# A change to a kernel

A Trainium2 kernel in raw Bass. Each change is traced through the code before it is run; then its result is given, and at the end why.

## The inputs

From the reference program:

~~~python
kernel_name = 'mk_gnn_ffn_d1_gnn_r8_b8a4d5'
~~~

The reference program's inputs, by name, type and shape:

~~~text
x: float32 [1250, 768]
src: int32 [41250]
dst: int32 [41250]
L0_gnn_W1: float32 [768, 768]
L0_gnn_att_src1: float32 [768]
L0_gnn_att_dst1: float32 [768]
L0_gnn_b1: float32 [768]
L0_gnn_W2: float32 [768, 768]
L0_gnn_att_src2: float32 [768]
L0_gnn_att_dst2: float32 [768]
L0_gnn_b2: float32 [768]
L0_ffn_Wqkv: float32 [768, 2304]
L0_ffn_Wproj: float32 [768, 768]
L0_ffn_Wrouter: float32 [768, 8]
L0_ffn_W1: float32 [8, 768, 384]
L0_ffn_W2: float32 [8, 384, 768]
L0_ffn_ln1_g: float32 [768]
L0_ffn_ln1_b: float32 [768]
L0_ffn_ln2_g: float32 [768]
L0_ffn_ln2_b: float32 [768]
~~~

## The kernel

This version passes the check below. Parts that the changes do not touch are left out, as marked.

~~~python
import numpy as np
import concourse.bass as bass
from concourse import mybir
from contextlib import ExitStack
N = 1250
P = 125
T = N // P
D = 768
KD = D // 128
HALF = D // 2
EDGES = 41250
H = 12
# ... lines 13 to 21 left out
NG = N // GQ
# ... lines 23 to 25 left out
BANK = 512
S = 128
TILES = (2 * N + NE * (S - 1)) // S
# ... lines 29 to 43 left out
PACK = -(-N // 3)
# ... lines 45 to 67 left out
        self.eng, self.sem, self.base, self.turn, self.n = eng, sem, 0, 0, 0
    def did(self, ins):
        ins.then_inc(self.sem, 1)
        self.n += 1
# ... lines 72 to 74 left out
        self.base, self.n, self.turn, self.per = self.base + self.n, 0, i * per, per
# ... lines 76 to 78 left out
def build(nc, x, src, dst, gw1, gas1, gad1, gb1, gw2, gas2, gad2, gb2,
# ... lines 80 to 85 left out
    hid_d = nc.dram_tensor("hid_d", (N, D), f32).ap()
    xa_d = nc.dram_tensor("xa_d", (N, D), f32).ap()
    xn_d = nc.dram_tensor("xn_d", (N, D), f32).ap()
    xg_d = nc.dram_tensor("xg_d", (N, ROW), f32).ap()
    base = (nc.sbuf_base + 63) // 64 * 64
    top = [0]
    def put(name, shape, dt, at=None):
# ... lines 93 to 116 left out
    far = put("far", [P, FARS, N], bf16)
    esb = put("esb", [P, N], f32)
    LAT = top[0]
    lg2 = put("lg2", [P, 2, N], f32)
    cand = put("cand", [P, N], bf16)
# ... lines 122 to 124 left out
    assert top[0] <= FREE + 2 * 4 * KD * N + 32
    top[0] = FREE + 2 * (4 * KD * N + 16)
# ... lines 127 to 139 left out
    pthi = put("pthi", [P, 2, N], f32r, at=WAT)
    ptlo = put("ptlo", [P, 2, N], f32r, at=put.end)
    diag1 = put("diag1", [P, N], f32, at=WAT)
# ... lines 143 to 181 left out
    xthi = put("xthi", [128, KD, N], f32r, at=XT)
    xtlo = put("xtlo", [128, KD, N], f32r, at=put.end)
    VAT = put.end
    val = put("val", [P, H // 2, T, 128], f32, at=VAT)
    HEADS = put.end
    outt = put("outt", [128, H // 2, T * 128], f32, at=VAT)
    qst = put("qst", [128, 2, N], f32r, at=HEADS)
    q2 = put("q2", [128, 2, N], f32r, at=put.end)
    kst = put("kst", [128, 2, N], f32r, at=put.end)
    k2 = put("k2", [128, 2, N], f32r, at=put.end)
    raw = put("raw", [128, 2, N], f32, at=put.end)
# ... lines 193 to 200 left out
    zt = put("zt", [128, N], f32, at=put.end)
# ... lines 202 to 235 left out
    both = put("both", [P, T, NE], f32, at=put.end)
# ... lines 237 to 279 left out
    with ctx:
        ps = ctx.enter_context(nc.psum_tensor("ps", [128, 8 * BANK], f32))
        sems = {}
        def sem(name):
            if name not in sems:
                sems[name] = ctx.enter_context(nc.semaphore(name))
            return sems[name]
        def bank(b, rows=128, cols=BANK):
            return ps[0:rows, b * BANK:b * BANK + cols]
        def two(b, rows, cols):
            return ps[0:rows, b * BANK:(b + 2) * BANK].rearrange("p (a c) -> p a c", a=2)[:, :, 0:cols]
# ... lines 291 to 318 left out
        def split_act(act, n, stage, hi, chunks=range(KD)):
            for k in chunks:
                act.wait_ge(sem(f"w_in{k % 2}"), 16 * (KD // 2 * n + k // 2 + 1))
                act.activation(hi[:, k, :], stage[:, k % 2, :], ACT.Copy).then_inc(sem("w_hi"), 1)
# ... lines 323 to 327 left out
        def transposes2(pe, t):
# ... lines 329 to 334 left out
            for k in range(KD):
                at = k // 3 * BANK + k % 3 * P
                last = pe.transpose(ps[:, at:at + P], hin[:, u, k * 128:(k + 1) * 128], ident[0:P, 0:P])
# ... lines 338 to 357 left out
        def higher2(act, t):
            act.wait_ge(sem("tile_raw"), T + t + 3)
            act.wait_ge(sem("tile_y"), T + t + 1)
            act.activation(halves(txhi2[:, t % 2, :]), two(0, 128, 3 * P), ACT.Copy).then_inc(sem("tile_hi"), 1)
        def result2(act, t):
            act.wait_ge(sem("tile_y"), T + t + 3)
            act.wait_ge(sem("agg_sum"), T + 2)
            act.activation(halves(hhi[:, t, :]), two(4 + 2 * (t % 2), P, HALF), ACT.Copy).then_inc(sem("tile_yhi"), 1)
# ... lines 366 to 402 left out
        def broadcast2_pe(pe):
# ... lines 404 to 408 left out
            pe.matmul(bank(3, P, 125), ones[:, 0:P], diag1[:, 1125:N], start=True, stop=True)\
                .then_inc(sem("agg_esb_raw"), 1)
        def broadcast2_act(act):
            act.wait_ge(sem("agg_esb_raw"), 3)
            act.activation(halves(esb[:, 0:1000]), two(0, P, 500), ACT.Copy).then_inc(sem("agg_esb"), 1)
            act.activation(esb[:, 1000:1125], bank(2, P, 125), ACT.Copy).then_inc(sem("agg_esb"), 1)
            act.wait_ge(sem("agg_esb_raw"), 4)
            act.activation(esb[:, 1125:N], bank(3, P, 125), ACT.Copy).then_inc(sem("agg_esb"), 1)
# ... lines 417 to 424 left out
        def v_turn(pe, t):
# ... lines 426 to 430 left out
            for k in range(KD):
                at = (t % 2 * 2 + k // 3) * BANK + k % 3 * P
                last = pe.transpose(ps[:, at:at + P], vtin[:, t % 3, k * 128:(k + 1) * 128], ident[0:P, 0:P])
# ... lines 434 to 449 left out
        def v_higher(act, t):
            act.wait_ge(sem("tile_raw"), 2 * T + t + 3)
            act.activation(xthi[:, :, t * P:(t + 1) * P].rearrange("p (a k) c -> p a k c", a=2),
                           two(t % 2 * 2, 128, 3 * P).rearrange("p a (k c) -> p a k c", k=3), ACT.Copy).then_inc(sem("tile_hi"), 1)
        def v_out(act, t):
            act.wait_ge(sem("tile_y"), 2 * T + t + 3)
            act.activation(val[:, :, t, :].rearrange("p (a r) c -> p a r c", a=2),
                           two(4 + 2 * (t % 2), P, HALF).rearrange("p a (r c) -> p a r c", c=128), ACT.Copy)\
# ... lines 458 to 487 left out
        def turned(pe, n, t, u):
            pe.wait_ge(sem("agg_w"), t + (T * n + 1))
            pe.wait_ge(sem("agg_lo"), t + (T * n + 1))
            for s in range(T):
                at = (s // 4) * BANK + s % 4 * P
                last = pe.transpose(ps[0:P, at:at + P], lg2[:, u, s * P:(s + 1) * P], ident[0:P, 0:P])
# ... lines 494 to 504 left out
        def agg_pe(pe, n):
            def sums(t, u, steps=range(2 * T)):
                for i in steps:
# ... lines 508 to 519 left out
        def nine_act(act):
            act.wait_ge(sem("agg_esb_raw"), 1)
            act.activation(halves(esb[:, 0:1000]), two(4, P, 500), ACT.Copy).then_inc(sem("agg_esb"), 1)
            act.activation(esb[:, 1000:1125], bank(0, P, 125), ACT.Copy).then_inc(sem("agg_esb"), 1)
        def last_act(act):
            act.wait_ge(sem("agg_esb_raw"), 2)
            act.activation(esb[:, 1125:N], bank(1, P, 125), ACT.Copy).then_inc(sem("agg_esb"), 1)
# ... lines 527 to 533 left out
        def higher(act, n, t):
            act.wait_ge(sem("agg_raw"), t + (T * n + 3))
            act.wait_ge(sem("agg_sum"), t + (T * n + 1))
            act.activation(halves(pthi[:, t % 2, 0:1000]), two(0, P, 500), ACT.Copy).then_inc(sem("agg_hi"), 1)
            act.activation(pthi[:, t % 2, 1000:N], bank(2, P, 250), ACT.Copy).then_inc(sem("agg_hi"), 1)
        def distant(act, n, t):
# ... lines 540 to 543 left out
            act.activation(far[:, t % FARS, :], cnt[:, t, 0:N], ACT.Relu, scale=-FAR, bias=viol[0:P, 2:3]).then_inc(sem("far_ready"), 1)
# ... lines 545 to 565 left out
            dve.wait_ge(sem("far_ready"), T * n + t + 1)
            order.did(dve.tensor_tensor_reduce(cand[:, :], esb[:, :], far[:, t % FARS, :], 1.0, -FAR, ALU.subtract, ALU.max,
                                               zsum[:, t % 2, 2:3]))
        def shift_sum(dve, order, n, t):
            order.wait()
            order.did(dve.tensor_scalar(zsum[:, t % 2, 3:4], zsum[:, t % 2, 2:3], ed[:, t:t + 1], -1.0, ALU.add, ALU.mult))
        def shift(dve, order, n, t):
            order.wait()
            dve.scalar_tensor_tensor(zsum[:, t % 2, 0:1], zsum[:, t % 2, 3:4], SLOPE, zsum[:, t % 2, 3:4], ALU.mult, ALU.min)\
                .then_inc(sem("agg_m"), 1)
        def leaky(dve, n, t):
            dve.wait_ge(sem("agg_sl"), t + (T * n + 1))
            dve.scalar_tensor_tensor(lg2[:, t % 2, :], esb[:, :], ed[:, t:t + 1], lg2[:, t % 2, :], ALU.add, ALU.max)\
                .then_inc(sem("agg_l"), 1)
        def weigh(dve, n, t):
            dve.wait_ge(sem("agg_e"), t + (T * n + 1))
            dve.scalar_tensor_tensor(lg2[:, t % 2, :], lg2[:, t % 2, :], 1.0, cnt[:, t, 0:N], ALU.mult, ALU.mult,
                                     accum_out=wsum[:, t:t + 1]).then_inc(sem("agg_w"), 1)
        def lower(dve, n, t):
            dve.wait_ge(sem("agg_hi"), 2 * t + (2 * T * n + 2))
            dve.tensor_tensor(halves(ptlo[:, t % 2, 0:1000]), two(0, P, 500), halves(pthi[:, t % 2, 0:1000]).bitcast(f32), ALU.subtract)
            dve.tensor_tensor(ptlo[:, t % 2, 1000:N], bank(2, P, 250), pthi[:, t % 2, 1000:N].bitcast(f32), ALU.subtract)\
                .then_inc(sem("agg_lo"), 1)
        def ending(dve, order, n, t, finish):
            order.did(dve.reciprocal(zsum[:, t % 2, 5:6], wsum[:, t:t + 1]))
            dve.wait_ge(sem("agg_sum"), t + (T * n + 3))
            order.wait()
            finish(t, t % 2)
        def agg_dve(dve, order, n, before, finish, after):
            def maximum(t):
                far_max(dve, order, n, t)
                shift_sum(dve, order, n, t)
                shift(dve, order, n, t)
            def step(k):
                if k == 0:
                    lower(dve, n, 0)
                if k + 1 < T:
                    weigh(dve, n, k + 1)
                if 0 < k < T:
                    lower(dve, n, k)
                before(k)
                if 0 <= k - 2 < T:
                    ending(dve, order, n, k - 2, finish)
                if k + 2 < T:
                    leaky(dve, n, k + 2)
                after(k)
                if k + 3 < T:
                    maximum(k + 3)
            maximum(0)
            leaky(dve, n, 0)
            maximum(1)
            weigh(dve, n, 0)
            leaky(dve, n, 1)
            maximum(2)
            dve.wait_ge(sem("agg_w"), T * n + 1)
            for k in range(T + 3):
                step(k)
            dve.wait_ge(sem("agg_w"), T * (n + 1))
        PV0 = UNITS + RING
        PAIR = 2 * UNITS
        ROUGH_AT = ((3, 5, 7, 9, 11, 13, 15, 17, 19, 21), (6, 8, 10, 12, 14, 16, 17, 19, 21, 22))
        OUT_AT = ((9, 13, 19, 23), (8, 14, 19, 23))
        MAXIMA_AT = (23, 23)
        SET_M_AT = (23, 23)
# ... lines 630 to 636 stand in the diff
        def by_pool(j):
            return j % 5 in (0, 2, 4)
        def wait_lo(eng, p, e, j):
            n = UNITS * e + j
            pool = by_pool(j)
            each = sum(by_pool(k) == pool for k in range(PAIR))
            count = sum(by_pool(k) == pool for k in range(n + 1)) - sum(by_pool(k) == pool for k in range(n + 1, 0))
            eng.wait_ge(sem("pr_lo_pool" if pool else "pr_lo"), each * p + (count + 3))
        def attention_pe(pe):
            pe.sem_inc(sem("pv"), PV0)
            def project(p, between=None, ahead=None):
                pe.wait_ge(sem("wq_lo"), p + 2)
                if not isinstance(p, int):
                    pe.wait_ge(sem("m_set"), 4 * p)
                for m in range(2):
                    for c, (at, n) in enumerate(CHUNKS):
                        if m:
                            pe.wait_ge(sem("raw_set"), 6 * p + c + 1)
                            if c == 2 and ahead:
                                ahead()
                        for k in range(KD):
                            last = three(pe, bank(c, 128, n), wqhi[:, m, k, :], wqlo[:, m, k, :],
                                         xthi[:, k, at:at + n], xtlo[:, k, at:at + n], k == 0, k == KD - 1)
                        last.then_inc(sem("qk_raw"), 1)
                        if m == c == 0 and between:
# ... lines 662 to 668 stand in the diff
                    if e == 1:
# ... lines 670 to 678 stand in the diff
                for t in range(T):
                    at = (t // 4) * BANK + t % 4 * P
                    last = pe.transpose(ps[0:1, at:at + P], mcol[:, e, t:t + 1], ident[0:P, 0:P])
                last.then_inc(sem("m_raw"), 1)
            def scores(p, e, j):
                g, kp = j // 5, j % 5
                b, ago = place(e, j)
                pe.wait_ge(sem("exp"), PAIR * p + (UNITS * e + j - ago + 1 + 3))
                for z in range(2):
                    kt = 2 * kp + z
                    o = ps[0:P, (3 + b) * BANK + z * GQ:(3 + b) * BANK + (z + 1) * GQ]
                    pe.matmul(o, kst[:, e, kt * P:(kt + 1) * P], qst[:, e, g * GQ:(g + 1) * GQ],
                              start=True, stop=False)
                    last = pe.matmul(o, k2[:, e, kt * P:(kt + 1) * P], q2[:, e, g * GQ:(g + 1) * GQ],
                                     start=False, stop=True)
                last.then_inc(sem("st"), 1)
            def weighted(p, e, j):
                g, kp = j // 5, j % 5
                r = (UNITS * e + j) % RING
                wait_lo(pe, p, e, j)
                if kp == 0:
                    pe.wait_ge(sem("o_row"), 2 * NG * p + (NG * e + g + 1))
                    if not (isinstance(p, int) and p == H // 2 - 1 and NG * e + g >= NG + 2):
                        pe.wait_ge(sem("o_part"), 2 * NG * p + (NG * e + g + 1))
                if j == 0:
                    pe.wait_ge(sem("v_set"), 2 * p + e + 1)
                b = (6 + (NG * e + g) % 2) * BANK
                for z in range(2):
                    kt = 2 * kp + z
                    hi, lo = prhi[:, r, z * GQ:(z + 1) * GQ], prlo[:, r, z * GQ:(z + 1) * GQ]
                    pe.matmul(ps[:, b:b + GQ], vhi[:, e, kt, :], hi, start=kt == 0, stop=False)
                    pe.matmul(ps[0:HD, b:b + GQ], vlo[:, e, kt, :], hi, start=False, stop=False)
                    last = pe.matmul(ps[:, b:b + GQ], vhi[:, e, kt, :], lo, start=False, stop=kt == T - 1)
                last.then_inc(sem("pv"), 1)
            def start(p, e, between=lambda j: None):
                pe.wait_ge(sem("m_set"), 4 * p + (2 * e + 2))
                pe.wait_ge(sem("qk_split"), 2 * p + (e + 1))
                pe.wait_ge(sem("q2_set"), 2 * p + (e + 1))
                for j in range(LAG):
                    scores(p, e, j)
                    between(j)
            def head(p, e, other):
                for j in range(LAG, UNITS):
                    scores(p, e, j)
                    weighted(p, e, j - LAG)
                    if other is not None and j in ROUGH_AT[e]:
                        rough(*other, ROUGH_AT[e].index(j))
                    if other is not None and j == MAXIMA_AT[e]:
                        maxima(*other)
            def tail(p, e, js=range(UNITS - LAG, UNITS)):
                for j in js:
                    weighted(p, e, j)
            def pair(p, last):
                head(p, 0, (p, 1))
                if not last:
                    tail(p, 0, (UNITS - 3, UNITS - 2))
                    project(p + 1, lambda: tail(p, 0, (UNITS - 1,)), lambda: start(p, 1))
                    head(p, 1, (p + 1, 0))
                    start(p + 1, 0, lambda j: weighted(p, 1, UNITS - LAG + j))
                else:
                    start(p, 1, lambda j: weighted(p, 0, UNITS - LAG + j))
                    head(p, 1, None)
                    tail(p, 1)
            for i in range(T - 2):
                v_turn(pe, i + 1)
                v_half(pe, i // 2, i % 2)
            v_turn(pe, T - 1)
            v_half(pe, T // 2 - 1, 0)
            pe.wait_ge(sem("tile_lo"), 3 * T + 2)
            project(0)
            v_half(pe, T // 2 - 1, 1)
            for t in range(T):
                rough(0, 0, t)
                v_half(pe, (T + t) // 2, t % 2)
            maxima(0, 0)
            pe.wait_ge(sem("tile_yfree"), 3 * T + 2)
            start(0, 0)
            with pe.Fori(0, H // 2 - 1) as p:
                pair(p, False)
            pair(H // 2 - 1, True)
        def attention_act(act):
            def split_qk(p):
                act.wait_ge(sem("wq_in"), 32 * p + 32)
                if not isinstance(p, int) or p > 0:
                    act.wait_ge(sem("qk_raw"), 6 * p)
                act.activation(wqhi[:, :, :, :].rearrange("p m k c -> p (m k c)"),
                               wqst[:, :, :, :].rearrange("p m k c -> p (m k c)"), ACT.Copy).then_inc(sem("wq_hi"), 1)
            def set_raw(p, chunks=range(6)):
                if (not isinstance(p, int) or p > 0) and chunks[0] == 0:
                    act.wait_ge(sem("qk_split"), 2 * p)
                for j in chunks:
                    m, c = j // 3, j % 3
                    at, n = CHUNKS[c]
                    act.wait_ge(sem("qk_raw"), 6 * p + (j + 1))
                    act.activation(raw[:, m, at:at + n], bank(c, 128, n), ACT.Copy).then_inc(sem("raw_set"), 1)
            def set_k(p, e):
                r = 64 * e
                act.wait_ge(sem("raw_set"), 6 * p + 6)
                act.wait_ge(sem("q_hi"), 2 * p + e + 1)
# ... lines 778 to 786 stand in the diff
            def numerators(p, e, g):
                act.wait_ge(sem("pv"), PAIR * p + (UNITS * e + 5 * g + 5 + PV0))
                if e == g == 0:
                    act.wait_ge(sem("v_set"), 2 * p + 2)
                b = (6 + (NG * e + g) % 2) * BANK
                act.activation(outt[64 * e:64 * e + HD, ds(p, 1), g * GQ:(g + 1) * GQ].rearrange("c o q -> c (o q)"),
                               ps[0:HD, b:b + GQ], ACT.Copy).then_inc(sem("o_part"), 1)
            def exps(p, e, between):
                for j in range(UNITS):
                    n = UNITS * e + j
                    act.wait_ge(sem("st"), PAIR * p + (n + 1))
                    act.wait_ge(sem("pv"), PAIR * p + (n + 1 + PV0 - RING))
                    act.activation(prhi[:, n % RING, :], bank(3 + n % 3, P, 2 * GQ), ACT.Exp, scale=float(HD) ** -0.5)
                    wait_lo(act, p, e, j - place(e, j)[1])
                    act.activation(prob[:, n % 3, :], bank(3 + n % 3, P, 2 * GQ), ACT.Exp, scale=float(HD) ** -0.5)\
                        .then_inc(sem("exp"), 1)
# ... lines 803 to 814 stand in the diff
                for g, j in enumerate(NUM_AT[0]):
                    steps[j] = lambda g=g: numerators(p, 0, g)
                if not isinstance(p, int) or p > 0:
                    steps[4] = lambda: numerators(p - 1, 1, NG - 1)
                exps(p, 0, steps)
                if not last:
                    for g, j in enumerate(NUM_AT[1]):
                        more[j] = lambda g=g: numerators(p, 1, g)
                    set_raw(p + 1, (0,))
                    numerators(p, 0, NG - 1)
                    set_raw(p + 1, range(1, 5))
                else:
                    more[4] = lambda: numerators(p, 0, NG - 1)
                    for t in range(2):
                        more[O_HI_AT[t]] = lambda t=t: o_hi(act, t)
                exps(p, 1, more)
            act.sem_inc(sem("exp"), 3)
            act.sem_inc(sem("o_part"), 2)
            for t in range(T // 2 - 1):
                if t:
                    v_higher(act, 2 * t + 2)
                v_higher(act, 2 * t + 3)
                v_out(act, t)
                if t == 1:
# ... lines 839 to 846 stand in the diff
            pair(0, False)
            with act.Fori(0, H // 2 - 2) as i:
                pair(i + 1, False)
            pair(H // 2 - 1, True)
        def lower_part(eng, p, e, j, done):
            n = UNITS * e + j
            eng.wait_ge(sem("exp"), PAIR * p + (n + 1 + 3))
            if done == "pr_lo_pool":
                alone(eng)
            eng.tensor_tensor(prlo[:, n % RING, :], prob[:, n % 3, :], prhi[:, n % RING, :].bitcast(f32), ALU.subtract)\
                .then_inc(sem(done), 1)
        def lower_qk(dve, p, m):
            dve.wait_ge(sem("wq_hi"), p + 1)
            last = dve.tensor_tensor(wqlo[:, m, :, :], wqst[:, m, :, :], wqhi[:, m, :, :].bitcast(f32), ALU.subtract)
            if m == 1:
                last.then_inc(sem("wq_lo"), 1)
        def attention_dve(dve, order):
            dve.sem_inc(sem("o_row"), 2)
            dve.sem_inc(sem("pr_lo"), 3)
            dve.wait_ge(sem("set_pool"), HEADS_CLEAR)
            def split(p, e, step):
                r = 64 * e
                if step == 0:
                    dve.wait_ge(sem("raw_set"), 6 * p + 3)
                    if not isinstance(p, int) or p > 0:
                        dve.wait_ge(sem("st"), PAIR * p + (UNITS * e - UNITS))
                    dve.tensor_copy(qst[r:r + 64, e, :], raw[r:r + 64, 0, :]).then_inc(sem("q_hi"), 1)
                elif step == 1:
                    dve.wait_ge(sem("raw_set"), 6 * p + 6)
                    dve.tensor_copy(kst[r:r + 64, e, :], raw[r:r + 64, 1, :]).then_inc(sem("k_hi"), 1)
                elif step == 2:
                    dve.wait_ge(sem("q_hi"), 2 * p + e + 1)
                    dve.tensor_tensor(qst[64 - r:128 - r, e, :], raw[r:r + 64, 0, :], qst[r:r + 64, e, :].bitcast(f32),
# ... lines 880 to 886 stand in the diff
                dve.tensor_reduce(mcol[:, e, t:t + 1], ps[0:P, 0:N], AX.X, ALU.max, negate=True).then_inc(sem("max"), 1)
            def pv_done(p, e, g):
                dve.wait_ge(sem("pv"), PAIR * p + (UNITS * e + 5 * g + 5 + PV0))
                if e == g == 0:
                    dve.wait_ge(sem("v_set"), 2 * p + 2)
                return (6 + (NG * e + g) % 2) * BANK
            def heads(p, e, g):
                return outt[64 * e:64 * e + HD, ds(p, 1), g * GQ:(g + 1) * GQ].rearrange("c o q -> c (o q)")
            def outputs(p, e, g):
                b = pv_done(p, e, g)
                dve.tensor_copy(zt[64 * e:64 * e + HD, g * GQ:(g + 1) * GQ], ps[HD:2 * HD, b:b + GQ]).then_inc(sem("o_row"), 1)
            def last_outputs(p, g):
                b = pv_done(p, 1, g)
                z = zt[HD:2 * HD, g * GQ:(g + 1) * GQ]
                order.did(dve.reciprocal(z, ps[HD:2 * HD, b:b + GQ]))
                order.wait()
                dve.tensor_tensor(heads(p, 1, g), ps[0:HD, b:b + GQ], z, ALU.mult).then_inc(sem("o_row"), 1)
            def inverse(p, g, both):
                dve.wait_ge(sem("o_row"), 2 * NG * p + (g + 3))
                rows = 2 * HD if both else HD
                order.did(dve.reciprocal(zt[0:rows, g * GQ:(g + 1) * GQ], zt[0:rows, g * GQ:(g + 1) * GQ]))
            def quotients(p, g, both):
                order.wait()
                dve.wait_ge(sem("o_part"), 2 * NG * p + (g + 3))
                dve.tensor_tensor(heads(p, 0, g), heads(p, 0, g), zt[0:HD, g * GQ:(g + 1) * GQ], ALU.mult)
                if both:
                    dve.tensor_tensor(heads(p - 1, 1, g), heads(p - 1, 1, g), zt[HD:2 * HD, g * GQ:(g + 1) * GQ], ALU.mult)
            def head(p, e, other, steps, ending):
                for j in range(UNITS):
                    if other is not None and j in ROUGH_AT[e]:
                        maximum(*other, ROUGH_AT[e].index(j))
                    if not by_pool(j):
                        lower_part(dve, p, e, j, "pr_lo")
                    if j in OUT_AT[e]:
                        ending(OUT_AT[e].index(j))
                    if j in steps:
                        steps[j]()
            def turn(p, both):
                head(p, 0, (p, 1), {LOWER_QK_AT[m]: lambda m=m: lower_qk(dve, p + 1, m) for m in range(2)},
                     lambda g: outputs(p, 0, g))
                for g in range(NG):
                    if g == 2:
                        outputs(p, 0, NG - 1)
                    inverse(p, g, both)
                    quotients(p, g, both)
                split(p + 1, 0, 0)
                split(p + 1, 0, 2)
                head(p, 1, (p + 1, 0), {SPLIT_AT: lambda: split(p + 1, 0, 1), SPLIT_AT + 1: lambda: split(p + 1, 0, 3)},
                     lambda g: outputs(p, 1, g))
                for step in (0, 2, 1, 3):
                    split(p + 1, 1, step)
                outputs(p, 1, NG - 1)
            def last_turn(p):
                def apart(at, first):
                    steps = {j: lambda g=g: inverse(p, g + first, True) for g, j in enumerate(at)}
                    steps.update({j + 2: lambda g=g: quotients(p, g + first, True) for g, j in enumerate(at)})
                    return steps
                head(p, 0, (p, 1), apart(LAST_AT[0], 0), lambda g: outputs(p, 0, g))
                outputs(p, 0, NG - 1)
                steps = apart(LAST_AT[1], 3)
                steps.update({j: lambda t=t: o_lo(dve, t) for t, j in enumerate(O_LO_AT)})
                head(p, 1, None, steps, lambda g: last_outputs(p, g))
                last_outputs(p, NG - 1)
            for step in range(4):
# ... lines 951 to 961 left out
        def o_hi(act, t):
# ... lines 963 to 965 left out
            act.activation(oxhi[:, t % 2, :].rearrange("p (k c) -> p k c", k=KD), outt[:, :, t * P:(t + 1) * P], ACT.Copy)\
# ... lines 967 to 973 left out
        def o_pe(pe):
# ... lines 975 to 989 left out
            def turn(t):
# ... lines 991 to 996 left out
                for k in range(KD):
# ... lines 998 to 1001 left out
                    last = pe.transpose(ps[:, at:at + P], xnr[:, t % 2, k * 128:(k + 1) * 128], ident[0:P, 0:P])
# ... lines 1003 to 1037 left out
        def experts_pe(pe):
            def turn(j):
                pe.wait_ge(sem(f"g_in{j % 4}"), 16 * (j // 4 + 1))
                pe.wait_ge(sem("rows_lo"), T + j)
                for k in range(KD):
                    at = k // 3 * BANK + k % 3 * S
                    last = pe.transpose(ps[:, at:at + S], rows(j)[:, k * 128:(k + 1) * 128], ident[:, :])
# ... lines 1045 to 1054 left out
            def turn_h(j):
# ... lines 1056 to 1058 left out
                for f in range(KF):
                    last = pe.transpose(ps[:, 3 * BANK + f * S:3 * BANK + (f + 1) * S], gel[:, f * 128:(f + 1) * 128], ident[:, :])
# ... lines 1061 to 1221 left out
            sp.dma_start(xg_d.rearrange("(t p) c -> p t c", p=P)[:, :, D:ROW], gate[:, :, :]).then_inc(sem("gates_out"), 16)
            sp.wait_ge(sem("logit_raw"), T)
            for e in range(NE):
                if e >= 1:
                    sp.wait_ge(sem("w2_in"), 16 * e)
                if e == 2:
                    sp.wait_ge(sem("route_dve"), LAST_TILES)
                if e >= 2:
                    sp.wait_ge(sem("w2_lo"), sp.value_load(upto[0:1, e - 2:e - 1], min_val=1, max_val=TILES + 1))
                sp.dma_start(w2st[:, e % 2, :, :], w2.rearrange("e (k r) f -> e r k f", r=128)[e, :, :, :]).then_inc(sem("w2_in"), 16)
            for name in ("add_first", "add_second"):
                for r in range(3):
                    sp.wait_ge(sem(f"{name}{r}"), 16 * ((TILES + 2 - r) // 3))
        @block.gpsimd
        def _(pool):
            order = Order(pool, sem("pool_order"))
            pool.memset(eraw[:, :, :, :], -1).then_inc(sem("set_pool"), 1)
            order.did(pool.memset(ident[:, :], 0.0))
            order.did(pool.memset(edge[:, :, 0:LEAD], -1.0))
            order.did(pool.memset(lohi[:, 0, :], 0.0))
            order.did(pool.memset(lohi[:, 1, :], float(N)))
            order.did(pool.memset(lohi[:, 2, :], 0.0))
            order.wait()
            order.did(pool.affine_select(out=ident[:, :], in_=ident[:, :], compare_op=ALU.not_equal, fill=1.0,
                                         base=0, pattern=[[-1, 128]], channel_multiplier=1))
            for j in range(1, T):
                end = STARTS[j] + WINDOW if j < T - 1 else ECOLS
                order.did(pool.memset(lohi[:, 0, STARTS[j - 1] + WINDOW:end], float(P * j)))
            for j in range(T - 1):
                order.did(pool.memset(lohi[:, 1, STARTS[j]:STARTS[j + 1]], float(P * (j + 1))))
            order.wait()
            pool.sem_inc(sem("set_pool"), 1)
            order.did(pool.iota(iota[:, :], [[1, COUNTS_IN_ROW]], base=0, channel_multiplier=0, allow_small_or_imprecise_dtypes=True))
            order.did(pool.iota(selfc[:, :], [[P, T]], base=0, channel_multiplier=1, allow_small_or_imprecise_dtypes=True))
            order.did(pool.memset(ones[:, :], 1.0))
            order.did(pool.tensor_copy(identb[:, :], ident[0:P, 0:P]))
            order.did(pool.memset(selfw[:, :, :], 0.0))
            for m in range(3):
                for r in range(3):
                    order.wait()
                    order.did(pool.affine_select(out=selfw[:, m, :], in_=selfw[:, m, :], compare_op=ALU.not_equal, fill=256.0 ** r,
                                                 base=m - r, pattern=[[-3, 43]], channel_multiplier=1))
            order.wait()
            pool.sem_inc(sem("set_pool"), 1)
            pool.sem_inc(sem("wq_lo"), 1)
            def set_v(p, e, part):
                values = val[:, ds(p, 1), :, HD * e:HD * (e + 1)].rearrange("p o t c -> p (o t) c")
                if part == 0:
                    pool.wait_ge(sem("pv"), PAIR * p + (UNITS * e - UNITS + PV0))
                    alone(pool)
                    pool.tensor_copy(vhi[:, e, :, 0:HD], values).then_inc(sem("v_hi"), 1)
                else:
                    pool.wait_ge(sem("v_hi"), 2 * p + (e + 1))
                    alone(pool)
                    pool.tensor_tensor(vlo[:, e, :, :], values, vhi[:, e, :, 0:HD].bitcast(f32), ALU.subtract)\
                        .then_inc(sem("v_set"), 1)
            def head(p, e, steps):
                for j in range(UNITS):
                    if by_pool(j):
                        lower_part(pool, p, e, j, "pr_lo_pool")
                    if j in steps:
                        steps[j]()
            pool.sem_inc(sem("pr_lo_pool"), 3)
            pool.wait_ge(sem("agg_sum"), 2 * T + 2)
            order.did(pool.memset(q2[:, :, :].bitcast(f32), 0.0))
# ... lines 1287 to 1294 stand in the diff
            order.did(pool.memset(vhi[:, :, :, HD:].bitcast(f32), 1.0))
            order.wait()
            pool.wait_ge(sem("tile_yfree"), 3 * T + 2)
            set_v(0, 0, 0)
            set_v(0, 0, 1)
            with pool.Fori(0, H // 2 - 1) as p:
                head(p, 0, {0: lambda: set_v(p, 1, 0), 5: lambda: set_v(p, 1, 1)})
                head(p, 1, {0: lambda: set_v(p + 1, 0, 0), 5: lambda: set_v(p + 1, 0, 1)})
            steps, more = {0: lambda: set_v(H // 2 - 1, 1, 0), 5: lambda: set_v(H // 2 - 1, 1, 1)}, {}
            for k in range(KD):
                (steps, more)[k // 3][5 * (k % 3) + 10] = lambda k=k: split_pool(pool, 3, wpst, wphi, wplo, (k,))
            head(H // 2 - 1, 0, steps)
            head(H // 2 - 1, 1, more)
            leave(pool, "gpsimd")
            enter(pool, "gpsimd", PH_ATT)
            order.did(pool.iota(iota8[:, :], [[1, NE]], base=0, channel_multiplier=0, allow_small_or_imprecise_dtypes=True))
            order.did(pool.iota(iotap[:, :], [[1, S]], base=0, channel_multiplier=0, allow_small_or_imprecise_dtypes=True))
            order.did(pool.memset(reach[:, :, 0:1], 1.0))
            order.did(pool.iota(iotat[:, :], [[S, TILES]], base=0, channel_multiplier=0, allow_small_or_imprecise_dtypes=True))
            order.did(pool.iota(iotaf[:, :], [[1, TILES]], base=0, channel_multiplier=0, allow_small_or_imprecise_dtypes=True))
            order.did(pool.iota(slotid[:, :], [[S, TILES]], base=0, channel_multiplier=1, allow_small_or_imprecise_dtypes=True))
            order.did(pool.iota(token[:, :], [[P, T]], base=1, channel_multiplier=1, allow_small_or_imprecise_dtypes=True))
            order.did(pool.iota(twice[:, :], [[2 * P, T]], base=1, channel_multiplier=2, allow_small_or_imprecise_dtypes=True))
            order.did(pool.iota(thr[:, :], [[S, T]], base=0, channel_multiplier=0, allow_small_or_imprecise_dtypes=True))
            order.did(pool.memset(zmask[:, :, :], 1.0))
            order.did(pool.memset(ecol[:, 7, :], 1.0))
            order.did(pool.iota(ecol[:, 6, :].rearrange("p (a b) -> p a b", b=2), [[0, NE // 2], [1, 2]], base=0, channel_multiplier=0,
                                allow_small_or_imprecise_dtypes=True))
            order.did(pool.affine_select(out=tri[:, :], in_=ones[:, 0:P], compare_op=ALU.is_gt, fill=0.0,
                                         base=0, pattern=[[1, P]], channel_multiplier=-1))
            order.wait()
            order.did(pool.memset(zmask[:, :, 0:1], 0.0))
            order.wait()
            pool.sem_inc(sem("route_consts"), 1)
            for t in range(T):
                u = t % 2
                pool.wait_ge(sem("o_read"), t + 1)
                pool.dma_start(out[t * P:(t + 1) * P, :], accr[:, u, :], accum_op=ALU.add).then_inc(sem(f"sum_out{u}"), 16)
            def gather(j):
                if j >= 4:
                    pool.wait_ge(sem("rows_raw"), T + j - 3)
                    pool.wait_ge(sem("gslot"), j - 3)
                pool.indirect_dma_start(out=rows(j), out_offset=None, in_=xg_d[:, :],
                                        in_offset=bass.IndirectOffsetOnAxis(ap=index[:, 0, j:j + 1], axis=0))\
                    .then_inc(sem(f"g_in{j % 4}"), 16)
            def add_first(j):
                pool.wait_ge(sem("y_row2"), j + 1)
                pool.indirect_dma_start(out=out[:, :], out_offset=bass.IndirectOffsetOnAxis(ap=index[:, 1, j:j + 1], axis=0),
                                        in_=results(j), in_offset=None, compute_op=ALU.add,
                                        bounds_check=N - 1, oob_is_err=False)\
                    .then_inc(sem(f"add_first{j % 3}"), 16)
            def add_second(j):
                if j >= 1:
                    pool.wait_ge(sem(f"add_first{(j - 1) % 3}"), 16 * ((j - 1) // 3 + 1))
                pool.indirect_dma_start(out=out[:, :], out_offset=bass.IndirectOffsetOnAxis(ap=index[:, 2, j:j + 1], axis=0),
                                        in_=results(j), in_offset=None, compute_op=ALU.add,
                                        bounds_check=N - 1, oob_is_err=False)\
                    .then_inc(sem(f"add_second{j % 3}"), 16)
            pool.wait_ge(sem("marked"), 1)
            order.did(pool.tensor_tensor(marked[:, 1, :], marked[:, 1, :], twice[:, :], ALU.mult))
            order.wait()
            order.did(pool.tensor_tensor(marked[:, 0, :], marked[:, 1, :], token[:, :], ALU.subtract))
            order.wait()
            pool.tensor_scalar(marked[:, 1, :], marked[:, 0, :], -1.0, -1.0, ALU.mult, ALU.add).then_inc(sem("marked"), 1)
            for u in range(2):
# ... lines 1360 to 1374 left out
        def _(pe):
            pe.wait_ge(sem("set_pool"), CONSTS)
            pe.wait_ge(sem("start_dve"), EDGES_F)
            for a in range(2):
                for c in range(3):
                    last = pe.transpose(ps[:, a * BANK + c * 128:a * BANK + (c + 1) * 128], efl[:, a, c, :], ident[:, :])
            last.then_inc(sem("start_pe"), 1)
            pe.wait_ge(sem("start_dve"), VIOL)
            pe.matmul(ps[0:1, 2 * BANK:2 * BANK + 1], viol[:, 0:1], viol[:, 1:2], start=True, stop=True).then_inc(sem("start_pe"), 1)
# ... lines 1384 to 1389 left out
            def transposes1(t):
                pe.wait_ge(sem("h1_row"), t + 1)
                pe.wait_ge(sem("tile_lo"), t + 2)
                for k in range(KD):
                    at = k // 3 * BANK + k % 3 * P
                    last = pe.transpose(ps[:, at:at + P], tin[:, t % 2, k * 128:(k + 1) * 128], ident[0:P, 0:P])
# ... lines 1396 to 1480 left out
        def _(act):
            def stats(t):
# ... lines 1483 to 1485 left out
                act.activation(lnj[:, :], row, ACT.Copy, accum_out=lnc[:, t, 0:1]).then_inc(sem("ln"), 1)
                act.wait_ge(sem("ln"), 4 * t + 1)
                act.activation(lnc[:, t, 1:2], lnc[:, t, 0:1], ACT.Copy, scale=-1.0 / D).then_inc(sem("ln"), 1)
# ... lines 1489 to 1498 left out
            def higher1(t):
                act.wait_ge(sem("tile_raw"), t + 3)
                act.wait_ge(sem("tile_y"), t + 1)
                act.activation(halves(txhi[:, t % 2, :]), two(0, 128, 3 * P), ACT.Copy).then_inc(sem("tile_hi"), 1)
            def result1(t):
                act.wait_ge(sem("tile_y"), t + 3)
                act.activation(halves(hhi[:, t, :]), two(4 + 2 * (t % 2), P, HALF), ACT.Copy).then_inc(sem("tile_yhi"), 1)
            def counted(j):
                act.wait_ge(sem("oh_free"), WINDOW * (j + 1))
                act.activation(packed[:, j % 2, :], bank(count_bank(j), P, PACK), ACT.Copy).then_inc(sem("cnt_read"), 1)
            def unpacked(j):
                act.wait_ge(sem("cnt_read"), j + 1)
                act.activation(cnt[:, j, 0:3 * PACK].rearrange("p (c three) -> p c three", three=3),
                               packed[:, j % 2, :].bitcast(u8).rearrange("p (c four) -> p c four", four=4)[:, :, 0:3], ACT.Copy)\
# ... lines 1513 to 1516 left out
            def weights2(k):
                act.wait_ge(sem(f"w_in{k % 2}"), 16 * (KD // 2 + k // 2 + 1))
                act.wait_ge(sem("oh_free"), STEPS)
                act.activation(whi2[:, k, :], wst[:, k % 2, :], ACT.Copy).then_inc(sem("w_hi"), 1)
# ... lines 1521 to 1535 left out
            for g in range(SCHEDULE):
# ... lines 1537 to 1543 left out
                if g < 2 * KD and g % 2 == 0:
                    act.wait_ge(sem(f"w_in{g // 6}"), 16 * (KD // 2))
                    act.activation(whi[:, g // 2, :], wall[:, g // 2, :], ACT.Copy).then_inc(sem("w_hi"), 1)
# ... lines 1547 to 1598 left out
            def ahead(k):
# ... lines 1600 to 1602 left out
                if 0 <= k - 2 < KD:
                    act.activation(wvhi[:, k - 2, :], wvst[:, k - 2, :], ACT.Copy).then_inc(sem("w_hi"), 1)
# ... lines 1605 to 1613 left out
            def last_hi():
                act.wait_ge(sem("logit_raw"), T - 1)
                act.wait_ge(sem("tile_raw"), 3 * T + 3)
                act.activation(ythi[:, 0:3, :], bank(0, 128, 3 * P).rearrange("p (k c) -> p k c", k=3), ACT.Copy)\
                    .then_inc(sem("tile_hi"), 1)
                act.wait_ge(sem("rows_raw"), T)
                act.activation(ythi[:, 3:KD, :], bank(1, 128, 3 * P).rearrange("p (k c) -> p k c", k=3), ACT.Copy)\
                    .then_inc(sem("rows_hi"), 1)
            def y_hi(t):
# ... lines 1623 to 1625 left out
                act.activation(ythi[:, :, :].rearrange("p (a k) c -> p a (k c)", a=2), two(0, 128, 3 * P), ACT.Copy)\
# ... lines 1627 to 1631 left out
            act.activation(wrhl[:, :, 0:NE], wrst[:, :, :], ACT.Copy).then_inc(sem("route_act"), 1)
# ... lines 1633 to 1641 left out
            def split_w1(j):
# ... lines 1643 to 1645 left out
                act.activation(w1hi[:, j % 2, :, :].rearrange("p k c -> p (k c)"),
                               w1all[:, ds(e, 1), :, :].rearrange("p o k c -> p (o k c)"), ACT.Copy).then_inc(sem("w1_hi"), 1)
            def split_w2(j):
# ... lines 1649 to 1655 left out
                act.activation(w2hi[:, u, :, :].rearrange("p k c -> p (k c)"),
                               w2st[:, ds(s, 1), :, :].rearrange("p o k c -> p (o k c)"), ACT.Copy)\
                    .then_inc(sem("w2_hi"), 1)
            def x_hi(j):
                act.wait_ge(sem("rows_raw"), T + j + 1)
                act.activation(xhi[:, :, :].rearrange("p (a k) c -> p a (k c)", a=2), two(0, 128, 3 * S), ACT.Copy)\
# ... lines 1662 to 1667 left out
            def ht_hi(j):
# ... lines 1669 to 1671 left out
                act.activation(hthi[:, :, :].rearrange("p f c -> p (f c)"), bank(3, 128, KF * S), ACT.Copy).then_inc(sem("ht_hi"), 1)
            def row(j):
# ... lines 1674 to 1679 left out
                act.activation(halves(results(j)), two(4 + 2 * u, S, HALF), ACT.Copy, scale=gslot[:, j:j + 1])\
# ... lines 1681 to 1707 left out
        def _(dve):
# ... lines 1709 to 1741 left out
            dve.tensor_scalar(flag[0:1, 0:1], ps[0:1, 2 * BANK:2 * BANK + 1], 0.0, None, ALU.is_gt).then_inc(sem("start_dve"), 1)
# ... lines 1743 to 1887 left out
            with dve.Else():
                order.n = at_branch
                dve.memset(ps[0:P, 2 * BANK:4 * BANK], 0.0).then_inc(sem("cleared"), 1)
# ... lines 1891 to 2168 left out
def kernel(**inputs):
# ... lines 2170 to 2177 left out
    o = nc.dram_tensor("out_0_dram", (N, D), mybir.dt.float32, kind="ExternalOutput").ap()
# ... lines 2179 to 2181 left out
~~~

## The check

Each version is built for the chip and then run in the instruction-level simulator with its race detector on. The run must end, and the outputs must be finite and agree with the reference within bounds. A version can fail by a data race, a semaphore race, a deadlock, NaN or inf, wrong values, a read of memory that it has not written, or a refusal by the build. The simulator fills memory that was never written with NaN and refuses most reads of bytes that still belong to an earlier tile.

## Change 1, to the kernel above

~~~diff
--- before.py
+++ after.py
@@ -630,7 +630,8 @@
         NUM_AT = ((8, 13, 18, 22), (9, 13, 18, 22))
         O_HI_AT, O_LO_AT = (18, 21), (20, 24)
         LAST_AT = ((10, 14, 20), (1, 5))
-        SPLIT_AT, SET_K_AT, SET_Q_AT, SPLIT_QK_AT, LOWER_QK_AT = 2, (0, 3), 7, 9, (12, 14)
+        SPLIT_AT, SET_K_AT, SET_Q_AT, SPLIT_QK_AT, LOWER_QK_AT = 2, (0, 3), (1, 4), 9, (12, 14)
+        ROUGH_PARTS = ((0, 0, 512), (1, 512, 1024), (0, 1024, N))
         def place(e, j):
             n = UNITS * e + j
             return n % 3, 2 if n < 2 else 3
@@ -662,7 +663,8 @@
                             between()
             def rough(p, e, t):
                 if t == 0:
-                    pe.wait_ge(sem("q_lo"), 2 * p + e + 1)
+                    pe.wait_ge(sem("q_hi"), 2 * p + e + 1)
+                    pe.wait_ge(sem("q2_set"), 2 * p + e + 1)
                     pe.wait_ge(sem("k_hi"), 2 * p + e + 1)
                     pe.wait_ge(sem("kst_set"), 2 * p + e + 1)
                     pe.wait_ge(sem("raw_set"), 6 * p + 6)
@@ -670,9 +672,10 @@
                         pe.wait_ge(sem("m_set"), 4 * p + 2)
                 else:
                     pe.wait_ge(sem("max"), 20 * p + 10 * e + t)
-                for c, (a, b) in enumerate(((0, 512), (512, 1024), (1024, N))):
-                    last = pe.matmul(bank(c, P, b - a), qst[:, e, t * P:(t + 1) * P],
-                                     kst[:, e, a:b], start=True, stop=True)
+                for other, a, b in ROUGH_PARTS:
+                    r = 64 * (1 - e if other else e)
+                    last = pe.matmul(ps[0:P, a:b], (q2 if other else qst)[r:r + 64, e, t * P:(t + 1) * P],
+                                     kst[r:r + 64, e, a:b], start=True, stop=True)
                 last.then_inc(sem("rough"), 1)
             def maxima(p, e):
                 pe.wait_ge(sem("max"), 20 * p + 10 * e + T)
@@ -778,9 +781,10 @@
                 act.activation(kst[64 - r:128 - r, e, :], raw[r:r + 64, 1, :], ACT.Copy).then_inc(sem("kst_set"), 1)
             def set_q(p, e):
                 r = 64 * e
-                act.activation(q2[r:r + 64, e, :], qst[r:r + 64, e, :].bitcast(f32), ACT.Copy).then_inc(sem("q2_set"), 1)
+                act.wait_ge(sem("q_hi"), 2 * p + e + 1)
+                act.activation(q2[64 - r:128 - r, e, :], qst[r:r + 64, e, :].bitcast(f32), ACT.Copy).then_inc(sem("q2_set"), 1)
             def set_m(p, e):
-                r = 64 * (1 - e)
+                r = 64 * e
                 act.wait_ge(sem("m_raw"), 2 * p + e + 1)
                 act.activation(halves(q2[r:r + 1, e, 0:1000]), two(0, 1, 500), ACT.Copy).then_inc(sem("m_set"), 1)
                 act.activation(q2[r:r + 1, e, 1000:N], bank(2, 1, 250), ACT.Copy).then_inc(sem("m_set"), 1)
@@ -803,12 +807,12 @@
                     if j in between:
                         between[j]()
             def pair(p, last):
-                steps = {SET_K_AT[0]: lambda: set_k(p, 1), SET_Q_AT: lambda: set_q(p, 1), SET_M_AT[0]: lambda: set_m(p, 1)}
+                steps = {SET_K_AT[0]: lambda: set_k(p, 1), SET_Q_AT[0]: lambda: set_q(p, 1), SET_M_AT[0]: lambda: set_m(p, 1)}
                 more = {}
                 if not last:
                     steps[SPLIT_QK_AT] = lambda: split_qk(p + 1)
                     more = {LAG - 1: lambda: set_raw(p + 1, (5,)), SET_K_AT[1]: lambda: set_k(p + 1, 0),
-                            SET_Q_AT: lambda: set_q(p + 1, 0), SET_M_AT[1]: lambda: set_m(p + 1, 0)}
+                            SET_Q_AT[1]: lambda: set_q(p + 1, 0), SET_M_AT[1]: lambda: set_m(p + 1, 0)}
                 else:
                     for k in range(KD):
                         (steps, more)[k // 3][5 * (k % 3) + 9] = lambda k=k: split_act(act, 3, wpst, wphi, (k,))
@@ -839,8 +843,8 @@
                     split_qk(0)
             set_raw(0)
             set_k(0, 0)
+            set_q(0, 0)
             v_out(act, T // 2 - 1)
-            set_q(0, 0)
             for t in range(T // 2, T):
                 v_out(act, t)
             set_m(0, 0)
@@ -880,7 +884,7 @@
                                       ALU.subtract).then_inc(sem("q_lo"), 1)
                 else:
                     dve.wait_ge(sem("k_hi"), 2 * p + e + 1)
-                    dve.tensor_tensor(k2[r:r + 64, e, :], raw[r:r + 64, 1, :], kst[r:r + 64, e, :].bitcast(f32),
+                    dve.tensor_tensor(k2[64 - r:128 - r, e, :], raw[r:r + 64, 1, :], kst[r:r + 64, e, :].bitcast(f32),
                                       ALU.subtract).then_inc(sem("qk_split"), 1)
             def maximum(p, e, t):
                 dve.wait_ge(sem("rough"), 20 * p + (10 * e + t + 1))
@@ -1287,8 +1291,8 @@
             pool.wait_ge(sem("v_row"), T)
             order.did(pool.memset(k2[:, :, :].bitcast(f32), 0.0))
             order.wait()
-            order.did(pool.memset(k2[64:65, 0, :].bitcast(f32), 1.0))
-            order.did(pool.memset(k2[0:1, 1, :].bitcast(f32), 1.0))
+            order.did(pool.memset(k2[0:1, 0, :].bitcast(f32), 1.0))
+            order.did(pool.memset(k2[64:65, 1, :].bitcast(f32), 1.0))
             order.wait()
             pool.sem_inc(sem("set_pool"), 1)
             pool.wait_ge(sem("tile_y"), 3 * T + 2)
~~~

### Trace

**1. Hunks in order.**
- Constants: `SET_Q_AT` becomes the pair `(1, 4)`; a new `ROUGH_PARTS` names three column ranges.
- `rough` waits: `q_lo` goes, `q_hi` and `q2_set` come in.
- `rough` matmuls: 64-row operands from `qst` or `q2`, with `kst`, into `ps[0:P, a:b]` (banks 0, 1, 2).
- `set_q`: gains a wait on `q_hi` and writes `q2[64 - r:128 - r, e, :]`. `set_m`: its row becomes `r = 64 * e`.
- `pair` on ScalarE: dictionary keys 1 and 4 for `set_q`.
- ScalarE prologue: `set_q(0, 0)` moves ahead of `v_out(act, T // 2 - 1)`.
- VectorE split step 3: `k2` output goes to rows `64 - r`.
- Pool: the ones rows of `k2` become row 0 for e=0 and row 64 for e=1.

**2. Algebra of the scores.** For e=0, r=0. `qst` rows 0-63 hold q-hi and rows 64-127 hold q-lo. `kst` holds k-hi in both halves, so the first matmul of `scores` is unchanged. Now `q2` rows 64-127 hold q-hi, and `k2` rows 64-127 hold `raw - kst`, which is k-lo. Row 0 of `q2` holds the negated maximum and row 0 of `k2` holds 1.0. Rows 1-63 keep the pool zeros in both. The second matmul therefore gives q-hi·k-lo plus the maximum. For e=1, r=64: data sit in rows 0-63, the maximum and the one in row 64. Data writes cover rows `64 - r` to `128 - r`, so row r is never overwritten. All four sites moved together.

**3. Algebra of `rough`.** Part 0 for e=0 uses `qst[0:64]` with `kst[0:64]`. Part 1 has r=64 and uses `q2[64:128]` with `kst[64:128]`. Part 2 is like part 0. Every part is q-hi·k-hi; q-lo is dropped. For e=1, part 1 has r=0 and uses `q2[0:64]`, the copy of q-hi. The result feeds only the maximum, which is added to every score of a query and so appears in both numerator and row sum. A slightly different maximum cancels in the quotient. No wrong value follows.

**4. Shapes and banks.** The stationary operand is [64, 125]; the moving operands have 512, 512 and 226 columns. Both operands of a matmul start at the same partition, 0 or 64, which the Trainium skill allows as a row position. The outputs start at columns 0, 512 and 1024, one bank each. Can two row tiles meet in one bank? The skill's PSUM page warns against that. Parts 0 and 2 use one row half in banks 0 and 2, and part 1 uses the other half in bank 1. The next trip waits on `sem("max")`, whose increment follows VectorE's read of all 1250 columns. The t=0 trip waits `raw_set` at 6p+6, hence the projection matmuls have finished. Scores lie in banks 3-5 and weighted sums in 6-7. No bank is shared between row tiles in flight.

**5. Removed `q_lo` wait.** Who now orders the lo rows of `qst` before `scores`, which reads all 128 rows? `start` has `pe.wait_ge(sem("qk_split"), 2 * p + (e + 1))`. Step 3 increments that and comes after step 2 on VectorE in every printed call: `(0, 2, 1, 3)`, the initial `range(4)`, and 0, 2 before the `SPLIT_AT` steps. VectorE is strict FIFO, so the later completion covers the earlier write. `rough` itself reads only rows r of `qst`, while a concurrent step 2 writes rows `64 - r`: disjoint partitions.

**6. First reads by `rough`.** `qst` hi is under `q_hi`; `kst` rows r under `k_hi`; the other rows under `kst_set`; `q2` rows `64 - r` under `q2_set`. Counts for p=0: `rough(0,0,0)` needs `q2_set` 1 from `set_q(0, 0)`. `rough(p,1,0)` needs 2p+2 from `set_q(p, 1)`, and `rough(p+1,0,0)` needs 2p+3 from `set_q(p + 1, 0)`. ScalarE issues them in that order, one increment each.

**7. Overwriting `q2`, `k2` and `qst`.** `set_q(p+1, 0)` waits `q_hi` at 2p+3. That comes from split step 0, which waits `st` at PAIR·(p+1)−UNITS, that is all scores of (p,0); the earlier rough matmuls complete before them because matmuls complete in program order. For e=1 the wait is `st` at PAIR·(p+1), all scores of pair p. Step 3 on `k2` follows step 0 on VectorE. Can step 0 overwrite `qst` while `set_q` still reads it? `start` waits `q2_set` before those scores, so `st` implies that the copy has ended. `set_m` writes row r of `q2` after `m_raw`, outside the rows that `rough` reads; its old readers, the previous scores, are finished as well.

**8. Moved prologue copy.** Does `set_q(0, 0)` meet the pool memset of `q2` or block ScalarE? Pool clears `q2`, then `k2`, sets the ones, waits, and increments `set_pool`. VectorE waits `set_pool` at `HEADS_CLEAR` before any split. The constant's value is left out, but the same gate also protects `k2` and nothing in the change alters the increments. `set_q` waits `q_hi`, so it lies behind that gate. `set_k(0, 0)` just ahead already waits `q_hi` 1 and `raw_set` 6, so the new wait adds no blocking.

**9. Dictionary keys.** `LAG` is left out, but `tail` over UNITS−3 to UNITS−1 as the whole remainder fixes it at 3. `steps` has 0, 1, 23, 9, the numerators 8, 13, 18, 22, and 4, and in the last pair also 14 and 19: no clash with 1. `more` when not last has 2, 3, 4, 23, 9, 13, 18, 22. `more[4]` as numerators exists only in the last pair, where no `set_q` is put there. Nothing is overwritten.

**10. Deadlock, head 0.** PE runs `rough(p,1,0)` at j=3 and waits for ScalarE's j=1. That exponential needs `st` of n=1, issued in `start`, and `wait_lo` at j−2 = −1, the previous pair. `set_k` at j=0 needs `q_hi` 2p+2, which VectorE gives before this turn through `split(p+1, 1, 0)` of the previous one. VectorE stops in `maximum` at j=3, after its j=1 lower part. The first pair's split of e=1 is in left-out lines, but the old `rough` also needed it. No cycle.

**11. Deadlock, head 1.** PE runs `rough(p+1,0,0)` at j=6, after scores 6 and weighted 3. ScalarE's j=4 needs `st` for j=4, `pv` that is already covered, and the lower part of j=1, done by VectorE before its j=6 `maximum`. `set_k` at j=3 needs `raw_set` 6(p+1)+6, given at j=2. The copy then runs at j=4. No cycle.

**12. Legality.** ScalarE copies between partitions 0 and 64, as `set_k` does. Step 3 has both SBUF inputs starting at partition r, so the cross-quadrant rule for VectorE inputs is not touched. Pool's ones rows start at 0 and 64.

**13. Weighing.** The riskiest new access is the PE read of `q2` in `rough`. It is closed by `pe.wait_ge(sem("q2_set"), 2 * p + e + 1)`, and the lost `q_lo` order is closed by `qk_split` in `start`. The remaining doubt is the builder's handling of 64-row operands at partition 64. The forecast is that the version passes.

Verdict before the run: it passes the check (chance of passing: 88 in 100).

### Result

The version passed the check. It also gave the right result on a Trainium2 chip.

## Why change 1 passed

A near version failed with a data race:

~~~text
PsumBankConflict: PSUM bank conflict (core 0): PE WRITE(ps) and the earlier PE WRITE(ps) both use PSUM bank 0, partitions 0-31, and nothing orders them: the earlier instruction is PE instruction #2994 and engine PE is only synchronized with PE instructions through #2975. PSUM collision: two Tensor Engine matmuls from different row tiles (stationary operands at SBUF partitions 0 and 64, tiling mode 64x128) write the same PSUM bank quadrant (partitions 0-124 and 0-124) without ordering. The PE array runs different row tiles of one tiling mode concurrently; on trn2 this is NRT error 1004 (PSUM_COLLISION) at 4 or more fp32 columns per matmul and silently wrong sums at 1-2 columns.
[cut]
~~~

From that version to this one:

~~~diff
--- before.py
+++ after.py
@@ -632,5 +632,5 @@
         LAST_AT = ((10, 14, 20), (1, 5))
         SPLIT_AT, SET_K_AT, SET_Q_AT, SPLIT_QK_AT, LOWER_QK_AT = 2, (0, 3), (1, 4), 9, (12, 14)
-        ROUGH_PARTS = ((0, 0, 400), (1, 512, 1024), (0, 1024, N), (1, 400, 512))
+        ROUGH_PARTS = ((0, 0, 512), (1, 512, 1024), (0, 1024, N))
         def place(e, j):
             n = UNITS * e + j
~~~

The change shares the three matmuls of each rough trip between two row halves of the PE array: `r = 64 * (1 - e if other else e)` puts the stationary operand at partition 0 or 64. The risk is two matmuls from different halves writing one PSUM bank with nothing between them. `ROUGH_PARTS = ((0, 0, 512), (1, 512, 1024), (0, 1024, N))` keeps this right: with 512 fp32 columns to a bank, the parts lie in banks 0, 1 and 2, and only the middle one uses the other half.

The near version differs only in that line. Its `(0, 0, 400)` and `(1, 400, 512)` both lie in bank 0, one from each half, with no wait between them inside a trip. The message reports exactly that: bank 0, stationary operands at partitions 0 and 64, two PE writes that nothing orders. The pair is likely the first and fourth parts of one trip.

The rule is in the message and in the Trainium skill's PSUM page: different row tiles may not access one bank at the same time, and software must order them. Between the trips of one head, `pe.wait_ge(sem("max"), 20 * p + 10 * e + t)` orders the writes to each bank; from one head to the next, where the halves swap, the wait on `sem("max")` in `maxima` does.

The trace in hindsight. Step 4 decided it: it gave each part its own bank, named the row-tile hazard and closed it with the banks and the `max` wait.

Step 12 holds where it says "ScalarE copies between partitions 0 and 64, as `set_k` does": for both values of e, `set_q` reads at `r = 64 * e` and writes at 64 - r, so the copy goes from 0 to 64 or from 64 to 0. 

Step 8 rested on the left-out value of `HEADS_CLEAR`, and step 10 on left-out lines for the first split of e=1. The pass settles both for the simulator, and the correct chip result settles the doubt about 64-row operands at partition 64.

To carry over. When a matmul is moved to another row half of the PE array, work out the PSUM bank of every output range and check that no two unordered matmuls from different row halves share a bank.
